# Rescheduling of the spill-table loads and the spill-row gather in the window-pair pipeline, with a separate schedule for the first pair

A Trainium2 kernel in Tile, reviewed for correctness before it was run.

## The reference

~~~python
import numpy as np
import jax
import jax.numpy as jnp
def _softmax(x, axis=-1):
    return jax.nn.softmax(x, axis=axis)
def _gelu(x):
    return jax.nn.gelu(x, approximate=True)
def _silu(x):
    return jax.nn.silu(x)
def _sigmoid(x):
    return jax.nn.sigmoid(x)
def _layernorm(x, axis=-1, eps=1e-5):
    m = jnp.mean(x, axis=axis, keepdims=True)
    v = jnp.var(x, axis=axis, keepdims=True)
    return (x - m) / jnp.sqrt(v + eps)
def _scatter_add(tgt, idx, src, axis=0):
    return tgt.at[idx].add(src)
def _segment_sum(src, seg, n):
    return jax.ops.segment_sum(src, seg, n)
kernel_name = 'mk_gnn_preln_d1_gnn_64_194223'
def setup_inputs(seed: int = 0):
    np.random.seed(seed)
    _w = jnp.asarray
    def _rec_inputs():
        import jax
        import jax.numpy as jnp
        _gk = jax.random.key(seed)
        x = -0.000202 + 1 * jax.random.normal(jax.random.fold_in(_gk, 1), (100000, 64), jnp.float32)
        _s = jax.random.randint(jax.random.fold_in(_gk, 2), (1600000,), 0, 100000, jnp.int32)
        _d = jax.random.randint(jax.random.fold_in(_gk, 3), (1600000,), 0, 100000, jnp.int32)
        _loop = jnp.arange(100000, dtype=jnp.int32)
        src = jnp.concatenate([_s, _d, _loop])
        dst = jnp.concatenate([_d, _s, _loop])
        _o = jnp.argsort(dst, stable=True)
        src = src[_o]
        dst = dst[_o]
        return x, src, dst
    x, src, dst = _rec_inputs()
    def _L0_gnn_setup():
        import jax, jax.numpy as jnp
        import numpy as np
        V = 100000
        E = 1600000
        C_IN = 64
        C_OUT = 64
        key = jax.random.key(seed)
        k1, k2, k3, k4, k5 = jax.random.split(key, 5)
        features = jax.random.normal(k1, (V, C_IN), dtype=jnp.float32)
        src = jax.random.randint(k2, (E,), 0, V, dtype=jnp.int32)
        tgt = jnp.sort(jax.random.randint(k3, (E,), 0, V, dtype=jnp.int32))
        W = jax.random.normal(k4, (C_OUT, 2 * C_IN), dtype=jnp.float32) * (1.0 / np.sqrt(2 * C_IN))
        b = jax.random.normal(k5, (C_OUT,), dtype=jnp.float32) * 0.01
        return {'features': features, 'src': src, 'tgt': tgt, 'W': W, 'b': b}
    _L0_gnn_all = _L0_gnn_setup()
    _L0_gnn_in = {k: v for k, v in _L0_gnn_all.items() if k in ('W', 'b', )}
    del _L0_gnn_all
    return {
        "x": x,
        "src": src,
        "dst": dst,
        "L0_gnn_W": _L0_gnn_in["W"],
        "L0_gnn_b": _L0_gnn_in["b"],
    }
def reference(x, src, dst, L0_gnn_W, L0_gnn_b):
    import jax
    import jax.numpy as jnp
    def _L0_gnn_ref(features, src, tgt, W, b):
        import jax, jax.numpy as jnp
        import numpy as np
        V = 100000
        E = 1600000
        C_IN = 64
        C_OUT = 64
        num_v = features.shape[0]
        local = features[tgt]
        nbr = features[src]
        x = jnp.concatenate([local, nbr - local], axis=-1)
        y = jnp.einsum('ec,oc->eo', x, W) + b
        s = jax.ops.segment_sum(y, tgt, num_segments=num_v)
        cnt = jax.ops.segment_sum(jnp.ones((y.shape[0],), y.dtype), tgt, num_segments=num_v)
        cnt = cnt[:, None]
        return jnp.where(cnt > 0, s / jnp.maximum(cnt, 1.0), 0.0)
    h = jnp.maximum(_layernorm(x, axis=-1), 0.0)
    x = x + _L0_gnn_ref(h, src, dst, L0_gnn_W, L0_gnn_b)
    return x
~~~

## The kernel before

This version read memory that it had not written, or went out of bounds:

~~~text
RuntimeError: Attempt to read data for DRAM tensor xs_d_69 accessed memory that's uninitialized
~~~

Parts that the change does not touch are left out, as marked.

~~~python
from contextlib import ExitStack
import numpy as np
import concourse.bacc as bacc
import concourse.bass as bass
import concourse.tile as tile
from concourse import mybir
from concourse._compat import with_exitstack
from concourse.bass import ds
from concourse.bass_utils import run_bass_kernel_spmd
from concourse.masks import make_identity
F32 = mybir.dt.float32
BF16 = mybir.dt.bfloat16
I32 = mybir.dt.int32
I16 = mybir.dt.int16
AF = mybir.ActivationFunctionType
ALU = mybir.AluOpType
AX = mybir.AxisListType
PSUM = bass.MemoryType.PSUM
DRAM = bass.MemoryType.DRAM
POOL = mybir.EngineType.Pool
SP = mybir.EngineType.SP
P = 128
EPS = 1e-5
J = 28
CHUNK = P * J
SB = 10
KB = 77
U0 = 1
KG = 16
JH = 14
LAG = 3
GATHER = 1230
STEP = 1560
GAP = 8
JA = 16
CH = 512
NT = CH // P
CS = 640
NB = CS // P
HALF = 256
NH = CH // HALF
SPILL = 32
PAD = 128
D = 4
NX = NT
BIAS = 0x30000000
END = 0x3A000000
H = 384
PIECE = 2048
PART = 1024
TG = 3
SUB = 8
def f32_of(bits):
    return float(np.array([bits], np.uint32).view(np.float32)[0])
def rows_of(v):
    return -(-(v + 2 * P) // (P * SUB)) * P * SUB
def nodes_per_step(npt):
    return max(t for t in range(SUB, 57, SUB) if npt % t == 0)
def plan(v, e):
    wl = 1 << int(np.log2(82 * v / CH * 1.05))
    ew = wl - PAD
    turns = max(1, min((P // 2 - U0) // SB,
                       round((e - FIRST * CHUNK - 2 * U0 * ew) / (2 * SB * ew + KB * CHUNK))))
    nw = 2 * (U0 + turns * SB)
    chunks = -(-(e - nw * ew) // CHUNK)
    return wl, nw, max(chunks, turns * KB)
FIRST = 74
@with_exitstack
def gnn_preln(ctx: ExitStack, tc, x, src_w, dst_w, src_p, dst_p, src_a, dst_a, wT, b, out, V, E):
    nc = tc.nc
    R, C = x.shape
    C1 = C + 1
    C3 = 3 * C
    CE = C3 + 1
    CT = C3 + 2
    NPT = R // P
    T = nodes_per_step(NPT)
    NW, EW = src_w.shape
    WL = EW + PAD
    SETS = NW // 2
    NCB = -(-V // CS)
    NS = NCB + NX
    NE = NS + 1
    SL = 6
    AHEAD = 8
    RT = max(R, NCB * CS)
    NCH = src_p.shape[0]
    PA = NCH - (SETS - U0) // SB * KB
    NMT = -(-NCH // P)
    NF = src_a.shape[0]
    ASIDE = V + P
    assert NS % 2 == 1 and NW <= P and PA >= 0
    consts = ctx.enter_context(tc.tile_pool(name="consts", bufs=1))
    dram = ctx.enter_context(tc.tile_pool(name="dram", bufs=1, space=DRAM))
    h = dram.tile([R, C], F32, name="h")
    h3 = dram.tile([RT, CT], BF16, name="h3")
    acc = dram.tile([R, C1], F32, name="acc")
    base_f = dram.tile([NMT, P], F32, name="base_f")
    base_i = dram.tile([NMT, P], I32, name="base_i")
    wb_d = dram.tile([NW, 1], I32, name="wb_d")
    ksort = dram.tile([NW * WL + NX * P, 1], I32, name="ksort")
    sr_d = dram.tile([SETS, NS, 2, P], I16, name="sr_d")
    dt_d = dram.tile([SETS, P, NS, 2 * NH * D], I16, name="dt_d")
    xs_d = dram.tile([NW, SPILL, 1], I32, name="xs_d")
    xt_d = dram.tile([NW, SPILL, 2 * NH * D], I16, name="xt_d")
    ident = consts.tile([P, P], F32, name="ident")
    make_identity(nc, ident)
    iota = consts.tile([P, P], F32, name="iota")
    nc.gpsimd.iota(iota, pattern=[[1, P]], base=0, channel_multiplier=0,
                   allow_small_or_imprecise_dtypes=True)
    eps = consts.tile([P, 1], F32, name="eps")
    nc.vector.memset(eps, EPS)
    w_sb = consts.tile([2 * C, C], F32, name="w_sb")
    nc.sync.dma_start(w_sb, wT)
    b_sb = consts.tile([P, C], F32, name="b_sb")
    nc.sync.dma_start(b_sb, b.to_broadcast([P, C]))
    base_b = consts.tile([P, NMT * P], F32, name="base_b")
    base_r = consts.tile([1, NMT * P], I32, name="base_r")
    pcol = consts.tile([P, 1], F32, name="pcol")
    nc.gpsimd.iota(pcol, pattern=[[0, 1]], base=0, channel_multiplier=1,
                   allow_small_or_imprecise_dtypes=True)
    wb_r = consts.tile([1, NW], I32, name="wb_r")
    turns = consts.tile([1, 2], I32, name="turns")
    ones = consts.tile([P, 1], F32, name="ones")
    nc.vector.memset(ones, 1.0)
    odd = consts.tile([P, 8], F32, name="odd")
# ... lines 127 to 132 left out
    cps = ctx.enter_context(tc.tile_pool(name="cps", bufs=1, space=PSUM))
    c32 = cps.tile([P, (CS + HALF) // 2], I32, name="c32")
    with tc.tile_pool(name="c16s", bufs=1) as c16s:
        c16_s = c16s.tile([P, CS + HALF], I16, name="c16_s")
        nc.gpsimd.iota(c16_s[:, :CS].rearrange("p (b s) -> p b s", b=NB), pattern=[[1, NB], [0, P]], base=0,
                       channel_multiplier=NB)
        nc.gpsimd.iota(c16_s[:, CS:], pattern=[[1, HALF]], base=0, channel_multiplier=0)
        nc.vector.tensor_scalar(c32, c16_s.bitcast(I32), 0, None, op0=ALU.bitwise_or)
    c16 = c32.bitcast(I16)
    who = c16[:, :CS].rearrange("p (b s) -> p b s", b=NB)
    upto = c16[:, CS:]
    with tc.tile_pool(name="pre", bufs=2) as pre, tc.tile_pool(name="small", bufs=4) as small, \
            tc.tile_pool(name="pre_ps", bufs=1, space=PSUM) as pre_ps:
        least = small.tile([P, NMT], F32, name="least", bufs=1)
        most = small.tile([P, NMT], F32, name="most", bufs=1)
        nc.vector.memset(least, 0.0)
        nc.vector.memset(most, 0.0)
        for m in range(NMT):
            n = min(P, NCH - m * P)
            d = pre.tile([P, CHUNK], I32, name="d")
# ... lines 153 to 157 left out
        span = small.tile([P, NMT], F32, name="span", bufs=1)
# ... lines 159 to 161 left out
        l_ps = pre_ps.tile([NMT, P], F32, name="l_ps")
        nc.tensor.transpose(l_ps, least, ident)
        l_f = small.tile([NMT, P], F32, name="l_f", bufs=1)
        nc.vector.tensor_copy(l_f, l_ps)
        l_i = small.tile([NMT, P], I32, name="l_i", bufs=1)
# ... lines 167 to 171 left out
        zeros = pre.tile([P, T, C1], F32, name="zeros", bufs=1)
# ... lines 173 to 178 left out
        for t in range(0, NPT, T):
            xt = pre.tile([P, T, C], F32, name="xt")
            nc.sync.dma_start(xt, x_v[:, t:t + T])
            st = small.tile([P, 4, T], F32, name="st")
# ... lines 183 to 185 left out
            sq = pre.tile([P, T, C], F32, name="sq")
# ... lines 187 to 189 left out
            rs = small.tile([P, T], F32, name="rs")
# ... lines 191 to 194 left out
            parts = pre.tile([P, T, CT], BF16, name="parts")
# ... lines 196 to 201 left out
    with tc.tile_pool(name="rows", bufs=5) as rows, \
            tc.tile_pool(name="index", bufs=2) as index, \
            tc.tile_pool(name="rows_ps", bufs=1, space=PSUM) as rows_ps:
        last = {}
        def number(at, engine, most):
            with tc.issue_after(last[engine].ins):
                return nc.values_load(at, engines=[engine], min_val=0, max_val=most)
        later = []
        count = [0, 0]
        def add_later(due, add):
            later.append((count[0] + due, add))
        def add_now(all_of_them=False):
            while later and (all_of_them or (later[0][0] <= count[0] and count[0] - count[1] >= GAP)):
                later.pop(0)[1]()
                count[1] = count[0]
        def one_hot(out, numbers, n):
            shape = [out.shape[0], out.shape[1], n // D, D]
            nc.vector.tensor_tensor(out.rearrange("p k (a d) -> p k a d", d=D),
# ... lines 220 to 222 left out
        def chunks(first, n, dynamic=None):
            def load(q):
                k = min(KG, n - q)
                at = slice(first + q, first + q + k) if dynamic is None else ds(dynamic + q, k)
                si = index.tile([P, KG, J], I32, name="si")
                nc.sync.dma_start(si[:, :k], src_p[at].rearrange("k p j -> p k j"))
                di = index.tile([P, KG, J], I32, name="di")
                nc.sync.dma_start(di[:, :k], dst_p[at].rearrange("k p j -> p k j"))
                rel = index.tile([P, KG, J], F32, name="rel", bufs=1)
                nc.vector.tensor_sub(rel[:, :k], di[:, :k], base_b[:, at][:, :, None].to_broadcast([P, k, J]))
                near = index.tile([P, KG, J, D], I16, name="near")
                nc.vector.tensor_scalar(near[:, :k], rel[:, :k, :, None].to_broadcast([P, k, J, D]), float(2 * CH), None,
                                        op0=ALU.min)
                to = index.tile([P, KG], I32, name="to")
                nc.vector.tensor_scalar(to[:, :k], base_b[:, at], pcol, None, op0=ALU.add)
                return si, near, to
            def addition(q, rows_to, sums):
                if dynamic is None:
                    nc.gpsimd.indirect_dma_start(
                        out=acc, out_offset=bass.IndirectOffsetOnAxis(ap=rows_to, axis=0),
                        in_=sums, in_offset=None, compute_op=ALU.add)
                else:
                    at = number(base_r[0:1, ds(dynamic + q, 1)], POOL, V)
                    nc.gpsimd.dma_start(acc[ds(at, P)], sums, accum_op=ALU.add)
            ahead = load(0)
            before = None
            for q in range(n + 1):
# ... lines 250 to 252 left out
                if q < n:
                    hot = rows.tile([P, J, P], BF16, name="hot", bufs=3)
                    nb = rows.tile([P, J, CT], BF16, name="nb")
                if before is not None:
                    ps = rows_ps.tile([P, CE], F32, name="ps")
                for j in range(J):
                    if q < n and j % JH == 0:
                        one_hot(hot[:, j:j + JH], near[:, u, j:j + JH], P)
                    if q < n:
# ... lines 262 to 264 left out
                        count[0] += 1
                    if before is not None:
                        nc.tensor.matmul(ps, lhsT=before[1][:, j], rhs=before[2][:, j, :CE], start=j == 0, stop=j == J - 1)
                    if q < n:
# ... lines 269 to 272 left out
                if before is not None:
                    sums = rows.tile([P, C1], F32, name="sums", bufs=LAG + 2)
# ... lines 275 to 280 left out
            add_now(True)
        def drain(events):
            for _ in events:
                pass
        def sort_windows(keys, piece, small, ps):
            pieces = [(a, min(PART, EW - a)) for a in range(0, EW, PART)]
            ends = piece.tile([NW, 2, len(pieces)], F32, name="ends", bufs=1)
            for i, (a, n) in enumerate(pieces):
                d = piece.tile([NW, PART], I32, name="d")
# ... lines 290 to 293 left out
            wb = piece.tile([NW, 4], F32, name="wb", bufs=1)
# ... lines 295 to 299 left out
            wb_i = piece.tile([NW, 1], I32, name="wb_i", bufs=1)
# ... lines 301 to 303 left out
            for a, n in pieces:
                d = piece.tile([NW, PART], I32, name="d")
                nc.sync.dma_start(d[:, :n], dst_w[:, a:a + n])
                s = piece.tile([NW, PART], I32, name="s")
                nc.sync.dma_start(s[:, :n], src_w[:, a:a + n])
                own = piece.tile([NW, PART], I32, name="own", bufs=1)
                nc.vector.tensor_tensor(own[:, :n], s[:, :n], d[:, :n], ALU.is_equal)
                nc.vector.tensor_scalar(d[:, :n], d[:, :n], wb[:, 0:1], None, op0=ALU.subtract)
                q = piece.tile([NW, PART], I32, name="q", bufs=1)
# ... lines 313 to 318 left out
            reg = min(PIECE, WL)
            def exchange(lo, hi, least_first, tmp):
                first, second = (ALU.min, ALU.max) if least_first else (ALU.max, ALU.min)
                nc.vector.tensor_tensor(lo, tmp, hi, first)
                nc.vector.tensor_tensor(hi, tmp, hi, second)
            k = 2
            while k <= WL:
                j = k // 2
                while j >= 1:
                    for a in range(0, WL, reg):
                        tmp = ps.tile([NW, PIECE // 2], F32, name="tmp")
                        if 2 * j <= reg:
# ... lines 331 to 333 left out
                            if k < reg:
                                r = keys[:, a:a + reg].rearrange("p (b d m s t) -> p b d m s t", d=2, m=k // (2 * j), s=2, t=j)
                                t5 = tmp[:, :reg // 2].rearrange("p (b d m t) -> p b d m t", d=2, m=k // (2 * j), t=j)
                                for up in range(2):
                                    exchange(r[:, :, up, :, 0], r[:, :, up, :, 1], not up, t5[:, :, up])
                            else:
                                exchange(r[:, :, 0], r[:, :, 1], not a // k % 2, t3)
                        else:
                            u = a // reg
                            lo = u * (reg // 2) // j * 2 * j + u * (reg // 2) % j
                            n = reg // 2
                            nc.scalar.copy(tmp[:, :n], keys[:, lo:lo + n])
                            exchange(keys[:, lo:lo + n], keys[:, lo + j:lo + j + n], not lo // k % 2, tmp[:, :n])
                        yield 2600 if k < reg else 2450
                    j //= 2
                k *= 2
            nc.sync.dma_start(ksort[:NW * WL].rearrange("(w l) o -> w (l o)", w=NW), keys.bitcast(I32))
            last = piece.tile([NX, P], F32, name="last", bufs=1)
# ... lines 352 to 354 left out
            lo = piece.tile([NW, NCB + 2], F32, name="lo", bufs=1)
            nc.gpsimd.iota(lo, pattern=[[step, NCB + 2]], base=-H, channel_multiplier=0,
                           allow_small_or_imprecise_dtypes=True)
            nc.vector.tensor_scalar(lo, lo, 0.0, float(WL - 2 * H + 1), op0=ALU.max, op1=ALU.min)
            pos = piece.tile([NW, NCB + 2], F32, name="pos", bufs=1)
            junk = piece.tile([NW, 2 * H - 1], F32, name="junk", bufs=1)
            nc.vector.memset(pos[:, 0:1], 0.0)
            nc.vector.memset(pos[:, NCB + 1:], float(EW))
            L = 2 * H - 1
# ... lines 364 to 368 left out
            edge = piece.tile([NW, 4, NCB], F32, name="edge", bufs=1)
# ... lines 370 to 375 left out
            size = piece.tile([NW, NCB + 1], F32, name="size", bufs=1)
# ... lines 377 to 381 left out
            over = piece.tile([NW, 2, NCB], F32, name="over", bufs=1)
# ... lines 383 to 386 left out
            xpos = piece.tile([NW, SPILL], F32, name="xpos", bufs=1)
# ... lines 388 to 391 left out
            xno = small.tile([NW, SPILL], F32, name="xno", bufs=1)
            nc.vector.tensor_scalar(xno, iota[:NW, :SPILL], over[:, 1, NCB - 1:], None, op0=ALU.is_ge)
            at = small.tile([NW, NS], F32, name="at", bufs=1)
            row = piece.tile([NW, 1], F32, name="row", bufs=1)
            nc.gpsimd.iota(row, pattern=[[0, 1]], base=0, channel_multiplier=WL,
                           allow_small_or_imprecise_dtypes=True)
            nc.vector.tensor_scalar(at[:, :NCB], pos[:, :NCB], row, None, op0=ALU.add)
            nc.vector.tensor_add(xpos, xpos, iota[:NW, :SPILL])
            nc.vector.tensor_scalar(xpos, xpos, row, float(P), op0=ALU.add, op1=ALU.add)
            xin = piece.tile([NW, SPILL], F32, name="xin", bufs=1)
            nc.vector.tensor_scalar(xin, xno, -1.0, 1.0, op0=ALU.mult, op1=ALU.add)
            nc.vector.tensor_mul(xpos, xpos, xin)
            xat = small.tile([NW, SPILL], I32, name="xat", bufs=1)
# ... lines 405 to 407 left out
                                        op0=ALU.add, op1=ALU.add)
            at_i = small.tile([NW, NS], I32, name="at_i", bufs=1)
            nc.vector.tensor_copy(at_i, at)
            first = small.tile([NW, NS], I32, name="first", bufs=1)
            nc.gpsimd.iota(first, pattern=[[CS, NS]], base=BIAS >> 9, channel_multiplier=0)
            nc.vector.memset(first[:, NCB:], (BIAS >> 9) + NCB * CS)
            slots[:] = at_i, first, xat, xno
        def fill_slots(piece):
            at_i, first, xat, xno = slots
            for c0 in range(0, NS, SL):
                m = min(SL, NS - c0)
                kf = piece.tile([NW, SL, P], I32, name="kf", bufs=2)
                for c in range(m):
                    last[POOL] = nc.gpsimd.indirect_dma_start(
                        out=kf[:, c], out_offset=None, in_=ksort,
                        in_offset=bass.IndirectOffsetOnAxis(ap=at_i[:, c0 + c:c0 + c + 1], axis=0))
                sr = piece.tile([NW, SL, P], I32, name="sr", bufs=1)
                nc.vector.tensor_scalar(sr[:, :m], kf[:, :m], 9, None, op0=ALU.logical_shift_right)
                nc.vector.tensor_tensor(sr[:, :m], sr[:, :m], first[:, c0:c0 + m, None].to_broadcast([NW, m, P]), ALU.subtract)
                s16 = piece.tile([NW, SL, P], I16, name="s16", bufs=2)
                nc.vector.tensor_scalar(s16[:, :m], sr[:, :m], float(2 * CS), -1.0, op0=ALU.min, op1=ALU.max)
                for i in range(2):
                    nc.sync.dma_start(sr_d[:, c0:c0 + m, i].rearrange("g c s -> g c s"),
                                      s16.rearrange("(g i) c s -> i g c s", i=2)[i][:, :m])
                nc.vector.tensor_scalar(kf[:, :m], kf[:, :m], CH - 1, None, op0=ALU.bitwise_and)
                df = piece.tile([NW, SL, P], F32, name="df", bufs=1)
                nc.scalar.copy(df[:, :m], kf[:, :m])
                dt = piece.tile([P, SETS, SL, 2, NH, D], I16, name="dt", bufs=1)
                q = 512 // NW
                for c in range(0, m, q):
                    n = min(q, m - c)
                    t_ps = g_ps.tile([P, 512], F32, name="gp")
                    t_ps = t_ps[:, :n * NW].rearrange("p (c w) -> p c w", c=n)
                    for i in range(n):
                        nc.tensor.transpose(t_ps[:, i], df[:, c + i], ident[:NW, :NW])
                    for i in range(n):
                        for half in range(NH):
                            nc.scalar.activation(
                                dt[:, :, c + i, :, half],
                                t_ps[:, i].rearrange("p (g i) -> p g i", i=2)[:, :, :, None].to_broadcast([P, SETS, 2, D]),
                                AF.Copy, bias=-float(half * HALF))
                for g in range(0, SETS, 16):
                    n = min(16, SETS - g)
                    nc.sync.dma_start(dt_d[g:g + n, :, c0:c0 + m].rearrange("g p c i -> p g (c i)"),
                                      dt[:, g:g + n, :m].rearrange("p g c i h d -> p g (c i h d)"))
                yield
            kx = piece.tile([NW, SPILL], I32, name="kx", bufs=1)
            for s in range(SPILL):
                last[POOL] = nc.gpsimd.indirect_dma_start(
                    out=kx[:, s:s + 1], out_offset=None, in_=ksort,
                    in_offset=bass.IndirectOffsetOnAxis(ap=xat[:, s:s + 1], axis=0))
            xs = piece.tile([NW, SPILL], I32, name="xs", bufs=1)
            nc.vector.tensor_scalar(xs, kx, 9, None, op0=ALU.logical_shift_right)
            nc.vector.tensor_scalar(xs, xs, float(-(BIAS >> 9)), float(V), op0=ALU.add, op1=ALU.min)
            nc.sync.dma_start(xs_d.rearrange("w s o -> w (s o)"), xs)
            nc.vector.tensor_scalar(kx, kx, CH - 1, None, op0=ALU.bitwise_and)
            rx = piece.tile([NW, 2, SPILL], F32, name="rx", bufs=1)
            nc.vector.scalar_tensor_tensor(rx[:, 0], xno, float(2 * CH), kx, op0=ALU.mult, op1=ALU.add)
            side = piece.tile([NW, 2], F32, name="side", bufs=1)
            side_i = piece.tile([NW, 1], I32, name="side_i", bufs=1)
            nc.vector.tensor_copy(side_i, pcol[:NW])
            nc.vector.tensor_scalar(side_i, side_i, 1, None, op0=ALU.bitwise_and)
            nc.vector.tensor_scalar(side[:, 0:1], side_i, float(2 * CH), None, op0=ALU.mult)
            nc.vector.tensor_scalar(side[:, 1:2], side[:, 0:1], -1.0, float(2 * CH), op0=ALU.mult, op1=ALU.add)
            xt = piece.tile([NW, SPILL, 2, NH, D], I16, name="xt", bufs=1)
            for i in range(2):
                nc.vector.tensor_scalar(rx[:, 1], rx[:, 0], side[:, i:i + 1], None, op0=ALU.add)
                for half in range(NH):
                    nc.vector.tensor_scalar(xt[:, :, i, half], rx[:, 1, :, None].to_broadcast([NW, SPILL, D]),
                                            float(-half * HALF), None, op0=ALU.add)
            nc.sync.dma_start(xt_d.rearrange("w s i -> w (s i)"), xt.rearrange("w s i h d -> w (s i h d)"))
            yield
        def pairs(base, n):
            total = a_ps.tile([P, NT, 512], F32, name="total")
            tabs, srs, dts, owns, beyond, ghots, dhots, gs = {}, {}, {}, {}, {}, {}, {}, {}
            def fetch(t):
                u, s = divmod(t, NE)
                if u >= n:
                    return
                if s < NS and s % SL == 0:
                    m = min(SL, NS - s)
                    srs[u, s // SL] = sr = load.tile([P, SL, 2, P], I16, name="srs", bufs=4)
                    last[SP] = nc.sync.dma_start(
                        sr[:, :m].rearrange("p c i s -> p (c i s)"),
                        sr_d[ds(base + u, 1), s:s + m].rearrange("o c i s -> o (c i s)").to_broadcast([P, m * 2 * P]))
                    dts[u, s // SL] = dt = load.tile([P, SL, 2 * NH, D], I16, name="dt", bufs=4)
                    nc.sync.dma_start(dt[:, :m].rearrange("p c i d -> p (c i d)"),
                                      dt_d[ds(base + u, 1), :, s:s + m].rearrange("o p c i -> p (o c i)"))
                if s < NCB and s % TG == 0:
                    m = min(TG, NCB - s)
                    tabs[u, s // TG] = tab = load.tile([P, TG, NB * CT], BF16, name="tab")
                    nc.sync.dma_start(tab[:, :m], h3[s * CS:(s + m) * CS].rearrange("(c p b) f -> p c (b f)", p=P, b=NB))
                if s == 2 * SL:
                    owns[u] = load.tile([P, 2, NB * CT], BF16, name="own", bufs=1)
                    for i in range(2):
                        at = number(wb_r[0:1, ds((base + u) * 2 + i, 1)], SP, V - CH)
                        nc.sync.dma_start(owns[u][:, i], h3[ds(at, CS)].rearrange("(p b) f -> p (b f)", p=P))
                if s == NE // 2:
                    at = ds((base + u) * 2, 2)
                    xs = load.tile([2 * SPILL, 1], I32, name="xs", bufs=2)
                    nc.sync.dma_start(xs, xs_d[at].rearrange("w s o -> (w s) o"))
                    xt = load.tile([2 * SPILL, 2 * NH, D], I16, name="xt", bufs=2)
                    nc.sync.dma_start(xt.rearrange("p i d -> p (i d)"), xt_d[at].rearrange("w s i -> (w s) i"))
                    rows_x = load.tile([2 * SPILL, CT], BF16, name="rows_x", bufs=2)
                    beyond[u] = xs, xt, rows_x
                if s == NE - SL:
                    xs, xt, rows_x = beyond[u]
                    last[POOL] = nc.gpsimd.indirect_dma_start(
                        out=rows_x, out_offset=None, in_=h3, in_offset=bass.IndirectOffsetOnAxis(ap=xs, axis=0))
            def one_hots(t):
                u, s = divmod(t, NE)
                if u < n:
                    m = min(2, NS - s)
                    c = s % SL
                    gh = hots.tile([P, 2, 2, NB, P], BF16, name="gh")
                    nc.vector.tensor_tensor(
                        gh[:, :m].rearrange("p c i b s -> p (c i) b s"),
                        srs[u, s // SL][:, c:c + m].rearrange("p c i s -> p (c i) s")[:, :, None, :].to_broadcast([P, 2 * m, NB, P]),
                        who[:, None].to_broadcast([P, 2 * m, NB, P]), ALU.is_equal)
                    dh = hots.tile([P, 2, 2, CH], BF16, name="dh")
                    one_hot(dh[:, :m].rearrange("p c i (h n) -> p (c i h) n", h=NH),
                            dts[u, s // SL][:, c:c + m].rearrange("p c i d -> p (c i) d"), HALF)
                    if m < 2:
                        one_hot(dh[:2 * SPILL, 1].rearrange("p i (h n) -> p (i h) n", h=NH), beyond[u][1], HALF)
                    for i in range(2):
                        ghots[t + i], dhots[t + i] = gh[:, i], dh[:, i]
            def pick(t):
                u, s = divmod(t, NE)
                if u < n and s < NS:
                    gp = g_ps.tile([P, 512], F32, name="gp")
                    gp = gp[:, :2 * CE].rearrange("p (i c) -> p i c", i=2)
                    for i in range(2):
                        row = tabs[u, s // TG][:, s % TG] if s < NCB else owns[u][:, i]
                        for b in range(NB):
                            nc.tensor.matmul(gp[:, i], lhsT=ghots[t][:, i, b], rhs=row[:, b * CT:b * CT + CE],
                                             start=b == 0, stop=b == NB - 1)
                    gs[t] = hots.tile([P, 2, CE], BF16, name="gs")
                    nc.scalar.copy(gs[t], gp)
            def put(t):
                u, s = divmod(t, NE)
                for i in range(2):
                    for b in range(NT):
                        o = 2 * i + b // 2
                        dh = dhots[t][:, i, b * P:b * P + P]
                        nc.tensor.matmul(total[:, o, b % 2 * CE:b % 2 * CE + CE],
                                         lhsT=dh if s < NS else dh[:2 * SPILL],
                                         rhs=gs[t][:, i] if s < NS else beyond[u][2][:, :CE],
                                         start=s == 0 and b % 2 == 0, stop=s == NE - 1, skip_group_check=True)
                if s < NE - 1:
                    return
                whole = load.tile([P, NT, 2 * CE], F32, name="whole", bufs=1)
                for o in range(NT):
                    nc.scalar.copy(whole[:, o], total[:, o, :2 * CE])
                whole = whole.rearrange("p o (k c) -> p (o k) c", k=2)
                for i in range(2):
                    sums = load.tile([P, NT, C1], F32, name="wsums", bufs=4)
                    for b in range(NT):
                        nc.vector.tensor_reduce(sums[:, b, :C], whole[:, NT * i + b, :C3].rearrange("p (s c) -> p c s", s=3),
                                                axis=AX.X, op=ALU.add)
                    nc.vector.tensor_copy(sums[:, :, C:], whole[:, NT * i:NT * i + NT, C3:])
                    def addition(w=(base + u) * 2 + i, sums=sums):
                        at = number(wb_r[0:1, ds(w, 1)], POOL, V - CH)
                        nc.gpsimd.dma_start(acc[ds(at, CH)].rearrange("(b p) c -> p b c", p=P), sums, accum_op=ALU.add)
                    add_later((LAG - 1) * J, addition)
            for t in range(AHEAD):
                fetch(t)
            one_hots(0)
            pick(0)
            for t in range(0, n * NE, 2):
                fetch(t + AHEAD)
                fetch(t + AHEAD + 1)
                one_hots(t + 2)
                pick(t + 1)
                put(t)
                pick(t + 2)
                put(t + 1)
                yield
        slots = []
        with tc.tile_pool(name="few", bufs=1) as few:
            ev = chunks(0, PA)
            owed = 0.0
            def gathers(ns):
                nonlocal owed
                owed += ns
                while owed > 0:
                    next(ev, None)
                    owed -= GATHER
            with tc.tile_pool(name="keys", bufs=1) as big, tc.tile_pool(name="piece", bufs=2) as piece, \
                    tc.tile_pool(name="sort_ps", bufs=2, space=PSUM) as ps:
                for ns in sort_windows(big.tile([NW, WL], F32, name="keys"), piece, few, ps):
                    gathers(ns)
            worst = few.tile([P, 1], F32, name="worst")
            nc.vector.tensor_reduce(worst, odd, axis=AX.X, op=ALU.max)
            with tc.tile_pool(name="w_ps", bufs=1, space=PSUM) as wps:
                w_ps = wps.tile([1, P], F32, name="w_ps")
                nc.tensor.transpose(w_ps, worst, ident)
                w_all = few.tile([1, 1], F32, name="w_all")
                nc.vector.tensor_reduce(w_all, w_ps, axis=AX.X, op=ALU.max)
                nc.vector.tensor_copy(turns[:, 0:1], w_all)
                nc.vector.tensor_scalar_mul(turns[:, 1:2], w_all, float(NF))
            with tc.tile_pool(name="load", bufs=3) as load, tc.tile_pool(name="hots", bufs=3) as hots, \
                    tc.tile_pool(name="g_ps", bufs=2, space=PSUM) as g_ps, \
                    tc.tile_pool(name="a_ps", bufs=1, space=PSUM) as a_ps:
                with tc.tile_pool(name="slots", bufs=2) as piece:
                    steps = pairs(0, U0)
                    for i, _ in enumerate(fill_slots(piece)):
                        gathers(GATHER)
                        for _ in range(SL // 2 if 2 < i < -(-NS // SL) else 0):
                            next(steps)
                for _ in steps:
                    gathers(2 * STEP)
                drain(ev)
                add_now(True)
                with tc.For_i(0, (SETS - U0) // SB, 1) as g:
                    ev = chunks(None, KB, PA + g * KB)
                    next(ev)
                    owed = 0.0
                    for _ in pairs(U0 + g * SB, SB):
                        owed += 2 * (KB * J - 1) / (SB * NE)
                        while owed > 0:
                            next(ev, None)
                            owed -= 1
                    drain(ev)
                    add_now(True)
    n_clear = nc.values_load(turns[0:1, 0:1], min_val=0, max_val=1)
    n_slow = nc.values_load(turns[0:1, 1:2], min_val=0, max_val=NF)
    with tc.tile_pool(name="clear", bufs=1) as one:
        zeros = one.tile([P, T, C1], F32, name="zeros")
        nc.vector.memset(zeros, 0.0)
        with tc.For_i(0, n_clear, 1):
            for t in range(0, NPT, T):
                nc.scalar.dma_start(acc_v[:, t:t + T], zeros)
    with tc.tile_pool(name="any", bufs=2) as edge, tc.tile_pool(name="any_c", bufs=1) as one, \
            tc.tile_pool(name="any_ps", bufs=4, space=PSUM) as edge_ps:
        aside = one.tile([P, 1], F32, name="aside")
        nc.vector.tensor_scalar_add(aside, pcol, float(ASIDE))
        before = one.tile([P, P], F32, name="before")
        nc.vector.tensor_scalar(before, iota, pcol, None, op0=ALU.is_lt)
        with tc.For_i(0, n_slow, 1) as c:
            si = edge.tile([P, JA], I32, name="si")
            nc.sync.dma_start(si, src_a[ds(c, 1)].rearrange("o p j -> p (o j)"))
            di = edge.tile([P, JA], I32, name="di")
            nc.sync.dma_start(di, dst_a[ds(c, 1)].rearrange("o p j -> p (o j)"))
            dr = edge.tile([P, P, JA], I32, name="dr")
            nc.scalar.dma_start(dr.rearrange("q p j -> q (p j)"),
                                dst_a[ds(c, 1)].rearrange("o p j -> o (p j)").to_broadcast([P, P * JA]))
            nb = edge.tile([P, JA, C1], F32, name="nb")
            nc.vector.memset(nb[:, :, C:], 1.0)
            for j in range(JA):
                nc.gpsimd.indirect_dma_start(
                    out=nb[:, j, :C], out_offset=None, in_=h,
                    in_offset=bass.IndirectOffsetOnAxis(ap=si[:, j:j + 1], axis=0))
            same = edge.tile([P, JA, P], F32, name="same")
            nc.vector.tensor_tensor(same, dr.rearrange("q p j -> q j p"),
                                    di[:, :, None].to_broadcast([P, JA, P]), ALU.is_equal)
            prior = edge.tile([P, JA, P], F32, name="prior")
            nc.vector.tensor_mul(prior, same, before[:, None, :].to_broadcast([P, JA, P]))
            first = edge.tile([P, JA], F32, name="first")
            nc.vector.tensor_reduce(first, prior, axis=AX.X, op=ALU.add)
            nc.vector.tensor_scalar(first, first, 0.0, None, op0=ALU.is_equal)
            to = edge.tile([P, JA], F32, name="to")
            nc.vector.tensor_scalar(to, di, aside, None, op0=ALU.subtract)
            nc.vector.tensor_mul(to, to, first)
            ti = edge.tile([P, JA], I32, name="ti")
            nc.vector.tensor_scalar(ti, to, aside, None, op0=ALU.add)
            for j in range(JA):
                ps = edge_ps.tile([P, C1], F32, name="ps")
                nc.tensor.matmul(ps, lhsT=same[:, j], rhs=nb[:, j], start=True, stop=True)
                sums = edge.tile([P, C1], F32, name="sums", bufs=4)
                nc.scalar.copy(sums, ps)
                nc.gpsimd.indirect_dma_start(
                    out=acc, out_offset=bass.IndirectOffsetOnAxis(ap=ti[:, j:j + 1], axis=0),
                    in_=sums, in_offset=None, compute_op=ALU.add)
    with tc.tile_pool(name="post", bufs=2) as post, tc.tile_pool(name="cat", bufs=3) as catp, \
            tc.tile_pool(name="post_ps", bufs=2, space=PSUM) as post_ps:
        for t in range(0, NPT, T):
            at = post.tile([P, T, C1], F32, name="at")
            nc.sync.dma_start(at, acc_v[:, t:t + T])
            ht = post.tile([P, T, C], F32, name="ht")
            nc.scalar.dma_start(ht, h_v[:, t:t + T])
            xt = post.tile([P, T, C], F32, name="xt")
            nc.sync.dma_start(xt, x_v[:, t:t + T])
            cnt = post.tile([P, 3, T], F32, name="cnt")
# ... lines 691 to 693 left out
            yt = post.tile([P, T, C], F32, name="yt")
            for u in range(0, T, SUB):
                us = slice(u, u + SUB)
                cat = catp.tile([P, SUB, 2 * C], F32, name="cat")
# ... lines 698 to 701 left out
                c_ps = post_ps.tile([P, SUB, P], F32, name="c_ps")
                for i in range(SUB):
                    nc.tensor.transpose(c_ps[:, i], cat[:, i], ident)
                catT = catp.tile([P, SUB, P], F32, name="catT")
                nc.scalar.copy(catT, c_ps)
                y_ps = post_ps.tile([P, SUB, C], F32, name="y_ps")
# ... lines 708 to 713 left out
def kernel(x, src, dst, L0_gnn_W, L0_gnn_b):
    x, src, dst = np.asarray(x), np.asarray(src), np.asarray(dst)
    V, C = x.shape
    E = src.shape[0]
    R = rows_of(V)
    wl, nw, nch = plan(V, E)
    ew = wl - PAD
    n = nw * ew
    def padded(a, n, fill):
        whole = np.full((n, *a.shape[1:]), fill, a.dtype)
        whole[:len(a)] = a
# ... lines 725 to 738 left out
    ins = [nc.dram_tensor(f"in_{n}", a.shape, mybir.dt.from_np(a.dtype), kind="ExternalInput").ap()
           for n, a in arrays.items()]
    out = nc.dram_tensor("out", (R, C), F32, kind="ExternalOutput").ap()
# ... lines 742 to 746 left out
~~~

## The change

The first window pair runs interleaved with `fill_slots`, which writes the slot tables group by group and the spill tables `xs_d` and `xt_d` at its very end. The change gives `pairs` a parameter `late`, so that the first pair loads the spill tables at fetch `NE - AHEAD` and gathers the spilled rows at fetch `NE - 2`, after `fill_slots` has finished. The pairs of the dynamic loop, whose tables are complete, load them early at `4 * SL` and gather at `5 * SL`, which leaves ample time before the rows are used.

~~~diff
--- before.py
+++ after.py
@@ -476,9 +476,9 @@
                     nc.vector.tensor_scalar(xt[:, :, i, half], rx[:, 1, :, None].to_broadcast([NW, SPILL, D]),
                                             float(-half * HALF), None, op0=ALU.add)
             nc.sync.dma_start(xt_d.rearrange("w s i -> w (s i)"), xt.rearrange("w s i h d -> w (s i h d)"))
             yield
-        def pairs(base, n):
+        def pairs(base, n, late=None):
             total = a_ps.tile([P, NT, 512], F32, name="total")
             tabs, srs, dts, owns, beyond, ghots, dhots, gs = {}, {}, {}, {}, {}, {}, {}, {}
             def fetch(t):
                 u, s = divmod(t, NE)
@@ -501,17 +501,17 @@
                     owns[u] = load.tile([P, 2, NB * CT], BF16, name="own", bufs=1)
                     for i in range(2):
                         at = number(wb_r[0:1, ds((base + u) * 2 + i, 1)], SP, V - CH)
                         nc.sync.dma_start(owns[u][:, i], h3[ds(at, CS)].rearrange("(p b) f -> p (b f)", p=P))
-                if s == NE // 2:
+                if s == (4 * SL if late is None else late):
                     at = ds((base + u) * 2, 2)
                     xs = load.tile([2 * SPILL, 1], I32, name="xs", bufs=2)
                     nc.sync.dma_start(xs, xs_d[at].rearrange("w s o -> (w s) o"))
                     xt = load.tile([2 * SPILL, 2 * NH, D], I16, name="xt", bufs=2)
                     nc.sync.dma_start(xt.rearrange("p i d -> p (i d)"), xt_d[at].rearrange("w s i -> (w s) i"))
                     rows_x = load.tile([2 * SPILL, CT], BF16, name="rows_x", bufs=2)
                     beyond[u] = xs, xt, rows_x
-                if s == NE - SL:
+                if s == (5 * SL if late is None else NE - 2):
                     xs, xt, rows_x = beyond[u]
                     last[POOL] = nc.gpsimd.indirect_dma_start(
                         out=rows_x, out_offset=None, in_=h3, in_offset=bass.IndirectOffsetOnAxis(ap=xs, axis=0))
             def one_hots(t):
@@ -608,9 +608,9 @@
             with tc.tile_pool(name="load", bufs=3) as load, tc.tile_pool(name="hots", bufs=3) as hots, \
                     tc.tile_pool(name="g_ps", bufs=2, space=PSUM) as g_ps, \
                     tc.tile_pool(name="a_ps", bufs=1, space=PSUM) as a_ps:
                 with tc.tile_pool(name="slots", bufs=2) as piece:
-                    steps = pairs(0, U0)
+                    steps = pairs(0, U0, NE - AHEAD)
                     for i, _ in enumerate(fill_slots(piece)):
                         gathers(GATHER)
                         for _ in range(SL // 2 if 2 < i < -(-NS // SL) else 0):
                             next(steps)
~~~

## The check

The check is the build for the chip, then a run in the instruction-level simulator with its race detector on. The run must end, and the outputs must be finite and agree with the reference within bounds. The ways it can end:

A. it passes
B. a data race: two accesses to the same memory (SBUF, PSUM or DRAM) that nothing orders, a PSUM bank conflict among them
C. a semaphore race: a wait that different increments can meet, or an increment or clear that is not ordered with a wait and can change what the wait sees
D. deadlock or hang: instructions wait on each other for ever, whether the build finds the cycle, the simulator stops, or the run times out
E. NaN or inf turns up in an output or on the way
F. wrong values: finite, but they differ from the reference by more than the check allows
G. a read of memory that was never written or still holds another tile's data, or an access out of bounds
H. the build refuses the kernel: no space, an operand or instruction that the hardware rules do not allow, or a check of the builder such as low-precision accumulation
I. the chip stops the program with an error

## The review, before the run

**Sizes.** With V = 100000, NCB = 157, so NS = 161 and NE = 162. `plan` gives WL = 16384, EW = 16256 and 5 turns. That makes NW = 102, SETS = 51, NCH = 459 and PA = 74.

**Spill tables, first pair (highest risk).** `fill_slots` yields 27 times for slot groups (i = 0..26). It yields a 28th time (i = 27) after the `xs_d` and `xt_d` stores.
- The condition `2 < i < -(-NS // SL)` admits i = 3..26, so 24 × 3 = 72 calls of `next(steps)` come before the stores.
- The 72nd call has t = 142 and fetches at most t + AHEAD + 1 = 151.
- The old trigger, `NE // 2` = 81, fired at t = 72, inside the interleaving. That explains the reported error.
- The new trigger, `NE - AHEAD` = 154, fires at t = 146, the 74th step. That step lies in `for _ in steps:`, after the generator is exhausted. The margin is one whole step.
- `xs_d` and `xt_d` are DRAM tiles, so Tile orders the load after the store, which now precedes it in the trace.

**Use after load.** The gather is at fetch 160 (t = 152), when `beyond[u]` already exists. `one_hots(160)` reads `beyond[u][1]` at t = 158, and `put(161)` reads `beyond[u][2]` at t = 160. Both follow their producers. `late` is tested with `is None`, so 154 is taken as given.

**Slot tables, first pair.** At the end of iteration i the highest fetch is 6i − 5, so the highest group is i − 1. That group is already stored to `sr_d` and `dt_d`. Group 26 (s = 156) is fetched at t = 148, after the fill.

**Dynamic loop.** Triggers 24 and 30 both exceed the 8 prelude fetches.
- For pair u + 1 the load happens 16 positions after the start of that pair's own processing. `put(161)` of pair u is traced before it.
- `xs`, `xt` and `rows_x` have `bufs=2`. The slot wanted belongs to pair u − 1, whose last readers are far back in program order, so no slot cycle arises.
- The largest index is (1 + 40 + 9) × 2 + 1 = 101, below NW = 102.
- `last[SP]` and `last[POOL]` are set inside the loop body before `number` needs them: by the `sr` load at s = 0, and by the row gathers or the `rows_x` gather.

**Pool queue.** In the loop the `rows_x` gather now tends to precede the previous pair's `acc` additions, which are due 56 counts later. It waits for the `xs` load and an old slot, neither of which depends on those additions. In the first pair it waits on `xs`, hence on `xs_d`, hence on `kx` gathers earlier in the same queue. There is no cycle.

**PSUM.** `total` takes 4 banks, `gp` 2, `ps` 1 and `c32` 1, which is 8 in all and unchanged. `start=s == 0 and b % 2 == 0` clears the bank once, and the second half then overwrites on clear bits. That agrees with the has_written rule on the Trainium skill's PSUM page. The copies to `whole` precede the next clear, and Tile orders them.

**Uninitialised parts.** At s = 160, m = 1 and only `dh[:2 * SPILL, 1]` is filled. `put(161)` reads only `dh[:2 * SPILL]`, and `pick(161)` is skipped by `s < NS`. `rows_x` is 64 rows and is filled whole by the gather. `xs_d` and `xt_d` are stored for all NW rows.

**Numerics.** Key values shifted right by 9 stay below 2^24, so the fp32 add and min are exact. The `xt` values fit int16, and the parity masks in `side` send each row to one window.

**Shapes and space.** No tile, shape or pool changed, and the previous version built and ran into the first pair.

**Least trust.** The part that the earlier run never reached deserves the least trust: the spill computation, the last table read `h3[99840:100480]`, and the loop after it. R is 100352, so rows 100352 to 100479 must be filled in lines that are left out. The explicit `RT` suggests that they are.

Chances: A 82%, B 2%, C 1%, D 4%, E 1%, F 4%, G 4%, H 2%, I 0%.

Forecast: A

## The result

The version passed the check.

## Why

The error before the change names `xs_d`, and the change only moves the `xs_d` and `xt_d` loads and the gather that uses them. The earlier run failed there and this one passed, so the place of the load in the code decided the outcome.

**Why the load had to move.** Tile tracks dependencies in the order in which the code issues accesses. A read of `xs_d` issued before the only store, `nc.sync.dma_start(xs_d.rearrange("w s o -> w (s o)"), xs)`, cannot wait for that store. The store stands in `fill_slots` after all 27 slot groups.
- Iterations 3 to 26 of the fill loop each make three `next(steps)` calls, 72 in all. The last has t = 142 and fetches at most 151.
- The old trigger, `NE // 2` = 81, is fetched at t = 72. That is the 37th call, in iteration 15, well before the store.
- The new trigger, `NE - AHEAD` = 154, is fetched at t = 146. That is the 74th call, made by `for _ in steps:` after the generator is exhausted.

With the load after the store, Tile orders the two.

**Gather and readers.** In the first pair the gather is at fetch 160 (t = 152), after `beyond[u] = xs, xt, rows_x` at 154. `one_hots(160)` runs at t = 158 and `put(161)` at t = 160, so every reader follows its producer.

**Slot tables.** At the end of iteration i the highest fetch is 6i − 5, in group i − 1. That group was stored before yield i − 1, so `sr_d` and `dt_d` are never read ahead of their stores.

**The dynamic loop.** The triggers 24 and 30 lie past the eight prelude fetches. All tables were stored before `tc.For_i`. `bufs=2` gives each pair a slot last used two pairs earlier, whose final readers come before it in code order.

**Slips that would break it (not run).** If the first pair used the loop's `4 * SL`, fetch 24 would come at t = 16, the ninth call, in iteration 5. `xs_d` would again be read unwritten. Any `late` of 151 or less falls inside the interleaved calls. A `late` of 161 would make the gather look up `beyond[u]` before it exists.

**The margin belongs to this size (not run).** With G slot groups the last interleaved fetch is 6G − 11, while the trigger is NS − 7. Here these are 151 and 154. With NS = 157, G is still 27, the trigger becomes 150 and the fault returns.

**Not settled.** The old positions were 81 and 156. No run shows whether the loop pairs needed new ones, since their tables were complete either way. Nor does any run show whether the gather had to move from `NE - SL` to `NE - 2`. With the load at 154, `NE - SL` = 156 also follows it.

## On a chip

No run on a chip is shown. The Trainium skill's DMA page says that an accumulating DMA reads its destination and writes it later, and that another accumulate's or a plain DMA's write that lands in between is lost, so the additions into `acc` rest on Tile's waits there, and nothing shown tells how closely the simulator models that loss. The pass also says nothing of speed.

## The review in hindsight

The review was right, and the deciding step was counting calls rather than trusting the name `late`. It found 72 calls of `next(steps)` before the stores, a highest fetch of 151 and a trigger at 154. It also placed the old trigger at t = 72, inside the interleaving, which accounts for the printed error.

It then followed the value to its readers, `one_hots(160)` and `put(161)`, and checked the loop pairs for slots and for queue order on Pool.

One gap remains. "The margin is one whole step" is true for NS = 161, but the review did not say that the margin changes with NS. The formula `NE - AHEAD` and the call count `SL // 2 if 2 < i < -(-NS // SL)` do not move together, and at NS = 157 the trigger would fall inside the interleaved calls. This does not affect the checked shape.

## What to carry to other kernels

When a producer generator and a consumer generator are interleaved, count the consumer's furthest prefetch at each yield and compare it with the producer's last store. Tile orders a read only after stores that the code issued earlier, so a load issued too soon reads unwritten DRAM instead of waiting. After moving a load, follow it to the gather and to every reader, and recount the margin for each size the kernel may be built for.
